# A change to a kernel

A Trainium2 kernel in raw Bass. Each change is traced through the code before it is run; then its result is given, and at the end why.

## The inputs

From the reference program:

~~~python
kernel_name = 'mk_cond_resid_d2_seqx_r2_54c91c'
~~~

The reference program's inputs, by name, type and shape:

~~~text
x: float32 [8, 1024, 512]
itok_B_0_8: int32 [8]
itok_B_0_63: int32 [8]
L0_cond_W1: float32 [10, 512, 128]
L0_cond_b1: float32 [10, 128]
L0_cond_W2: float32 [10, 128, 512]
L0_cond_b2: float32 [10, 512]
L0_cond_gamma: float32 [10, 512]
L0_cond_beta: float32 [10, 512]
L1_cond_W: float32 [64, 512, 512]
L1_cond_b: float32 [64, 512]
~~~

## The kernel

This version passes the check below. Parts that the changes do not touch are left out, as marked.

~~~python
from contextlib import ExitStack
import concourse.bass as bass
from concourse import mybir
P = 128
def cond_resid_kernel(nc, x_rows, x_cols, l0_ids, l1_ids, w1_all, w2_all, b2_all, b1_cols,
                      ln_cols, w_all, b_cols, out_cols):
    f32, f32r, i32 = mybir.dt.float32, mybir.dt.float32r, mybir.dt.int32
    ALU = mybir.AluOpType
    ACT = mybir.ActivationFunctionType
    ds = bass.ds
    SAMPLES = l0_ids.shape[1]
    D = x_rows.shape[1]
    A = w1_all.shape[1]
    KC = D // P
    BLOCK = KC
    NB = BLOCK * P
    TILES = x_rows.shape[0] // P
    PER = TILES // SAMPLES
    BLOCKS = TILES // BLOCK
    assert A == P and NB == 512 and D == 512 and PER == 2 * BLOCK
    EPS = 1e-05
    LOAD_COLS, LOAD_ROWS = 10, 6
    XHI, XLO, UP = 7, 6, 5
    BIAS_ROWS = 3
    DOWN = 0
    NORM = -1
    OUT = -7
    FINISH = -8
    LAST = TILES - 1 - FINISH
    PLAIN_UP, PLAIN_DOWN = 2 * PER, PER
    OPEN = 11
    WARM_UPS = 20
    def there(i):
        return 0 <= i < TILES
    def w_part(s):
        m, part = s // PER, s % PER - (3 if s // PER == 0 else 2)
        return m, part if 0 <= m < SAMPLES and -1 <= part < KC else None
    def turned(s):
        first = {1: s - 5, 2: s - 4}.get(s % BLOCK, -1)
        return (first, first + 1) if there(first) else ()
    with ExitStack() as ctx:
        def sb(name, shape, dt=f32):
            return ctx.enter_context(nc.sbuf_tensor(name, shape, dt))
        def ps(name):
            return ctx.enter_context(nc.psum_tensor(name, [P, 512], f32))
        def sem(name):
            return ctx.enter_context(nc.semaphore(name))
        XC, XR, WR, OS = 16, 8, 8, 4
        xT = sb("xT", [P, XC, NB])
        xrow = sb("xrow", [P, XR, D])
        xT_hi = sb("xT_hi", [P, KC, NB], f32r)
        xT_lo = sb("xT_lo", [P, KC, NB], f32r)
        hT = sb("hT", [P, 2, NB])
        hT_hi = sb("hT_hi", [P, 2, NB], f32r)
        hT_lo = sb("hT_lo", [P, 2, NB], f32r)
        y = sb("y", [P, WR, D])
        x1T_hi = sb("x1T_hi", [P, WR, NB], f32r)
        x1T_lo = sb("x1T_lo", [P, WR, NB], f32r)
        out_sb = sb("out_sb", [P, OS, NB])
        w1 = sb("w1", [P, 2, KC, A])
        w2 = sb("w2", [P, 2, D])
        w = sb("w", [P, KC, D])
        w1_hi = sb("w1_hi", [P, 2, KC, A], f32r)
        w1_lo = sb("w1_lo", [P, 2, KC, A], f32r)
        w2_hi = sb("w2_hi", [P, 2, D], f32r)
        w2_lo = sb("w2_lo", [P, 2, D], f32r)
        w_hi = sb("w_hi", [P, 2, KC, D], f32r)
        w_lo = sb("w_lo", [P, 2, KC, D], f32r)
        b2_rows = sb("b2_rows", [P, 2, D])
        b1 = sb("b1", [P, SAMPLES])
# ... lines 71 to 85 left out
        h_ps = [ps(f"h_ps{k}") for k in range(2)]
        down_ps = [ps(f"down_ps{k}") for k in range(2)]
        turn_ps = [ps(f"turn_ps{k}") for k in range(2)]
# ... lines 89 to 95 left out
        w1_first_in = [sem(f"w1_first_in{k}") for k in range(KC)]
        w1_in = [sem(f"w1_in{k}") for k in range(2)]
# ... lines 98 to 100 left out
        gamma_beta_in = [sem(f"gamma_beta_in{m}") for m in range(SAMPLES)]
        b_in = [sem(f"b_in{m}") for m in range(SAMPLES)]
        up_done, down_done, turn_done, out_done = (sem(n) for n in ("up_done", "down_done", "turn_done", "out_done"))
        xhi_done, xlo_done = sem("xhi_done"), sem("xlo_done")
        relu_done, hhi_done, hlo_done = sem("relu_done"), sem("hhi_done"), sem("hlo_done")
        rowbias_done, y_done = sem("rowbias_done"), sem("y_done")
        stats_done, mean_var_done, std_done, rstd0_done, newton_done, rstd_done, shift_done, norm_done = (
            sem(n) for n in ("stats_done", "mean_var_done", "std_done", "rstd0_done", "newton_done", "rstd_done",
                             "shift_done", "norm_done"))
        merge_done, x1hi_done, x1lo_done, final_done = (
            sem(n) for n in ("merge_done", "x1hi_done", "x1lo_done", "final_done"))
        w1hi_done, w1lo_done, w2hi_done, w2lo_done, diag_done, whi_done, wlo_done = (
            sem(n) for n in ("w1hi_done", "w1lo_done", "w2hi_done", "w2lo_done", "diag_done", "whi_done", "wlo_done"))
        ident_zero, ident_done, eps_done = (sem(n) for n in ("ident_zero", "ident_done", "eps_done"))
        def wait_cols(engine, i):
            if i < KC:
                engine.wait_ge(first_cols_in[i], 16)
            else:
                pair, slots = i // 2, XC // 2
                before = 0 if pair % slots < KC // 2 else 1
                engine.wait_ge(cols_in[pair % slots], 16 * (pair // slots + before))
        block = ctx.enter_context(nc.Block())
        @block.sync
        def _(sp):
            row0 = {0: sp.value_load(l0_ids[0:1, 0:1], min_val=0, max_val=w1_all.shape[0] // D - 1)}
            row1 = {}
            def l0_row(m, rows):
                if m not in row0:
                    if m == 1:
                        sp.wait_ge(ids0_in, 16)
                    row0[m] = sp.value_load(ids0[0:1, m:m + 1], min_val=0, max_val=w1_all.shape[0] // D - 1)
                return sp.snap(row0[m] * rows)
            def l1_row(m, rows):
                if m not in row1:
                    if m == 0:
                        sp.wait_ge(ids1_in, 16)
                    row1[m] = sp.value_load(ids1[0:1, m:m + 1], min_val=0, max_val=w_all.shape[0] // D - 1)
                return sp.snap(row1[m] * rows)
            def load_w1(m):
                row = l0_row(m, D)
                if 2 <= m < 4:
                    sp.wait_ge(up_done, PER * (m - 1))
                if m >= 4:
                    sp.wait_ge(w1lo_done, m - 3)
                sp.dma_start(w1[:, m % 2], w1_all[ds(row, D), :].rearrange("(k p) a -> p k a", p=P)
                             ).then_inc(w1_in[m % 2], 16)
            def load_first_w1(k):
                row = l0_row(0, D)
                sp.dma_start(w1[:, 0, k], w1_all[ds(row + k * P, P), :]).then_inc(w1_first_in[k], 16)
            def load_w2(m):
                row = l0_row(m, A)
                if m == 2:
                    sp.wait_ge(down_done, PER)
                if m >= 3:
                    sp.wait_ge(w2lo_done, m - 2)
                sp.dma_start(w2[:, m % 2], w2_all[ds(row, A), :]).then_inc(w2_in[m % 2], 16)
            def load_w(m):
                row = l1_row(m, D)
                if m >= 1:
                    sp.wait_ge(wlo_done, KC * m)
                sp.dma_start(w[:], w_all[ds(row, D), :].rearrange("(k p) n -> p k n", p=P)).then_inc(w_in, 16)
            def load_b1(m):
                row = l0_row(m, P)
                sp.dma_start(b1[:, m:m + 1], b1_cols[ds(row, P), :]).then_inc(b1_in[m], 16)
            def load_b2(m):
                row = l0_row(m, 1)
                if m >= 2:
                    sp.wait_ge(rowbias_done, PER * (m - 1))
                sp.dma_start(b2_rows[:, m % 2, :], b2_all[ds(row, 1), :].to_broadcast([P, D])
                             ).then_inc(b2_in[m % 2], 16)
            def load_gamma_beta(m):
                row = l0_row(m, P)
                sp.dma_start(gamma_beta[:, m, :], ln_cols[ds(row, P), :]).then_inc(gamma_beta_in[m], 16)
            def load_b(m):
                row = l1_row(m, P)
                sp.dma_start(b[:, m, :], b_cols[ds(row, P), :]).then_inc(b_in[m], 16)
            def load_cols(i):
                m, half, k = i // PER, (i // BLOCK) % 2, i % KC
                if i >= XC:
                    sp.wait_ge(merge_done, i + 2 - XC)
                sp.dma_start(xT[:, i % XC:i % XC + 2, :],
                             x_cols[m * D + k * P:m * D + (k + 2) * P, half * NB:(half + 1) * NB]
                             .rearrange("(c p) n -> p c n", p=P)).then_inc(cols_in[i // 2 % (XC // 2)], 16)
            def load_rows(i):
                if i >= XR:
                    sp.wait_ge(y_done, i + 2 - XR)
                sp.dma_start(xrow[:, i % XR:i % XR + 2, :],
                             x_rows[i * P:(i + 2) * P, :].rearrange("(t p) d -> p t d", p=P)
                             ).then_inc(rows_in[i // 2 % (XR // 2)], 16)
            def store(i):
                m, half, k = i // PER, (i // BLOCK) % 2, i % KC
                sp.wait_ge(final_done, i + 1)
                sp.dma_start(out_cols[m * D + k * P:m * D + (k + 1) * P, half * NB:(half + 1) * NB],
                             out_sb[:, i % OS, :]).then_inc(stored[i % OS], 16)
            def opening():
                load_first_w1(0)
                load_first_w1(1)
                load_b1(0)
                load_b2(0)
                load_first_w1(2)
                load_first_w1(3)
                load_rows(0)
                load_w2(0)
                load_rows(2)
                load_w(0)
                load_cols(4)
                load_w1(1)
                load_cols(6)
                load_w2(1)
                load_cols(8)
                load_rows(4)
                load_b(0)
                load_gamma_beta(0)
                load_cols(10)
                load_rows(6)
                load_cols(12)
                load_b1(1)
                load_w1(2)
                load_b2(1)
                load_cols(14)
                load_rows(8)
                load_gamma_beta(1)
            def step(s):
                if s % 2 == 0 and XC <= s + LOAD_COLS < TILES:
                    load_cols(s + LOAD_COLS)
                if (s + 12) % PER == 0 and 3 <= (s + 12) // PER < SAMPLES:
                    load_w1((s + 12) // PER)
                if (s + 9) % PER == 0 and 2 <= (s + 9) // PER < SAMPLES:
                    load_w2((s + 9) // PER)
                    load_b1((s + 9) // PER)
                if (s + 8) % PER == 0 and 2 <= (s + 8) // PER < SAMPLES:
                    load_b2((s + 8) // PER)
                if (s + 3) % PER == 0 and 2 <= (s + 3) // PER < SAMPLES:
                    load_gamma_beta((s + 3) // PER)
                if s % 2 == 0 and there(s + LOAD_ROWS):
                    load_rows(s + LOAD_ROWS)
                if (s + 1) % PER == 0 and 1 <= (s + 1) // PER < SAMPLES:
                    load_w((s + 1) // PER)
                if s % PER == 2 and PER <= s < TILES:
                    load_b(s // PER)
                if there(s + FINISH):
                    store(s + FINISH)
            opening()
            for s in range(4, LAST + 1):
                step(s)
            for k in range(OS):
                sp.wait_ge(stored[k], 16 * (TILES // OS))
        @block.scalar
        def _(act):
            def load_first_cols(k):
                nc.scalar.dma_start(xT[:, k, :], x_cols[k * P:(k + 1) * P, 0:NB]).then_inc(first_cols_in[k], 16)
            def load_ids():
                nc.scalar.dma_start(ids0[:], l0_ids).then_inc(ids0_in, 16)
                nc.scalar.dma_start(ids1[:], l1_ids).then_inc(ids1_in, 16)
            def load_table():
                act.wait_ge(eps_done, 1)
                nc.scalar.activation(table[:], eps[:], ACT.Sqrt)
            def x_hi(i):
                wait_cols(act, i)
                if i >= PLAIN_UP + KC:
                    act.wait_ge(up_done, i - KC + 1)
                nc.scalar.copy(xT_hi[:, i % KC, :], xT[:, i % XC, :]).then_inc(xhi_done, 1)
            def w1_high(m):
                act.wait_ge(w1_in[m % 2], 16 * ((m + 1) // 2))
                if m >= 4:
                    act.wait_ge(up_done, PER * (m - 1))
                nc.scalar.copy(w1_hi[:, m % 2], w1[:, m % 2]).then_inc(w1hi_done, 1)
            def w2_high(m):
                act.wait_ge(w2_in[m % 2], 16 * (m // 2 + 1))
                if m >= 3:
                    act.wait_ge(down_done, PER * (m - 1))
                nc.scalar.copy(w2_hi[:, m % 2], w2[:, m % 2]).then_inc(w2hi_done, 1)
            def w_high(m, k):
                act.wait_ge(diag_done, m + 1)
                if m >= 2:
                    act.wait_ge(out_done, PER * (m - 1))
                nc.scalar.copy(w_hi[:, m % 2, k], w[:, k]).then_inc(whi_done, 1)
            def relu(blk):
                m = blk // 2
                act.wait_ge(up_done, BLOCK * (blk + 1))
                if blk % 2 == 0:
                    act.wait_ge(b1_in[m], 16)
                if 2 <= blk < 4:
                    act.wait_ge(down_done, BLOCK * (blk - 1))
                if blk >= 4:
                    act.wait_ge(hlo_done, blk - 3)
                nc.scalar.activation(hT[:, blk % 2, :], h_ps[blk % 2][:], ACT.Relu, bias=b1[:, m:m + 1]
                                     ).then_inc(relu_done, 1)
            def h_high(blk):
                act.wait_ge(relu_done, blk + 1)
                if blk >= 4:
                    act.wait_ge(down_done, BLOCK * (blk - 1))
                nc.scalar.copy(hT_hi[:, blk % 2, :], hT[:, blk % 2, :]).then_inc(hhi_done, 1)
            def standard(i):
                r = i % WR
                act.wait_ge(mean_var_done, i + 1)
                nc.scalar.activation(std[:, r:r + 1], mean_var[:, r, 1:2], ACT.Sqrt, bias=eps[:]
                                     ).then_inc(std_done, 1)
            def normalise(i):
                r = slice(i % WR, i % WR + 1)
                act.wait_ge(shift_done, i + 1)
                nc.scalar.activation(y[:, i % WR, :], y[:, i % WR, :], ACT.Identity, bias=shift[:, r],
                                     scale=rstd[:, r]).then_inc(norm_done, 1)
            def x1_high(i):
                beta = KC + i % KC
                act.wait_ge(merge_done, i + 1)
                if i >= WR:
                    act.wait_ge(out_done, BLOCK * (i // BLOCK - 1))
                nc.scalar.activation(x1T_hi[:, i % WR, :], turn_ps[i % 2][:], ACT.Identity,
                                     bias=gamma_beta[:, i // PER, beta:beta + 1]).then_inc(x1hi_done, 1)
            def finish(i):
                act.wait_ge(out_done, i + 1)
                if i % PER == 0:
                    act.wait_ge(b_in[i // PER], 16)
                if i >= OS:
                    act.wait_ge(stored[i % OS], 16 * (i // OS))
                nc.scalar.activation(out_sb[:, i % OS, :], out_ps[i % 2][:], ACT.Identity,
                                     bias=b[:, i // PER, i % KC:i % KC + 1]).then_inc(final_done, 1)
            def opening():
                for k in range(KC):
                    load_first_cols(k)
                load_ids()
                load_table()
                relu(0)
                standard(0)
                standard(1)
                standard(2)
                w_high(0, 0)
                normalise(0)
                w_high(0, 1)
                standard(3)
                w_high(0, 2)
                normalise(1)
                normalise(2)
                w2_high(1)
                normalise(3)
                relu(1)
                x1_high(0)
                x1_high(1)
                w_high(0, 3)
                x1_high(2)
                relu(2)
                x1_high(3)
                standard(4)
                h_high(2)
                w1_high(2)
                standard(5)
                finish(0)
                standard(6)
                normalise(4)
                standard(7)
                normalise(5)
                normalise(6)
                normalise(7)
                finish(1)
                x_hi(16)
                x1_high(4)
                x1_high(5)
                standard(8)
                standard(9)
                x1_high(6)
                x_hi(17)
                w_high(1, 0)
                x1_high(7)
                relu(3)
                finish(2)
                standard(10)
                normalise(8)
                h_high(3)
                normalise(9)
            def step(s):
                for i in turned(s):
                    x1_high(i)
                if there(s + FINISH):
                    finish(s + FINISH)
                if (s + UP) % BLOCK == BLOCK - 1 and there(s + UP):
                    relu((s + UP) // BLOCK)
                if there(s + XHI):
                    x_hi(s + XHI)
                if (s + UP) % BLOCK == BLOCK - 1 and there(s + UP):
                    h_high((s + UP) // BLOCK)
                if there(s + NORM):
                    normalise(s + NORM)
                m, part = s // PER, s % PER
                if part == 0 and m + 1 < SAMPLES:
                    w1_high(m + 1)
                if part == 4 and m + 1 < SAMPLES:
                    w2_high(m + 1)
                m, k = w_part(s)
                if k is not None and k >= 0:
                    w_high(m, k)
                if there(s + DOWN):
                    standard(s + DOWN)
# ... lines 394 to 397 left out
        def _(dve):
            nc.vector.memset(eps[:], EPS).then_inc(eps_done, 1)
            def add_rows(i):
                dve.wait_ge(down_done, i + 1)
                dve.wait_ge(rowbias_done, i + 1)
                if i >= WR:
                    dve.wait_ge(turn_done, BLOCK * (i // BLOCK - 1))
                nc.vector.tensor_tensor(y[:, i % WR, :], down_ps[i % 2][:], xrow[:, i % XR, :], ALU.add
                                        ).then_inc(y_done, 1)
            def statistics(i):
                dve.wait_ge(y_done, i + 1)
                nc.vector.bn_stats(stats[:, i % WR, :], y[:, i % WR, :]).then_inc(stats_done, 1)
            def mean_variance(i):
                dve.wait_ge(stats_done, i + 1)
                nc.vector.bn_aggr(mean_var[:, i % WR, :], stats[:, i % WR, :]).then_inc(mean_var_done, 1)
            def rstd_start(i):
                r = slice(i % WR, i % WR + 1)
                dve.wait_ge(std_done, i + 1)
                nc.vector.tensor_scalar(neg_half_var[:, r], mean_var[:, i % WR, 1:2], -0.5, -0.5 * EPS,
                                        ALU.mult, ALU.add)
                nc.vector.reciprocal(rstd0[:, r], std[:, r]).then_inc(rstd0_done, 1)
            def rstd_newton(i):
                r = slice(i % WR, i % WR + 1)
                dve.wait_ge(rstd0_done, i + 1)
                nc.vector.tensor_scalar(newton[:, r], neg_half_var[:, r], rstd0[:, r], rstd0[:, r],
                                        ALU.mult, ALU.mult).then_inc(newton_done, 1)
            def rstd_end(i):
                r = slice(i % WR, i % WR + 1)
                dve.wait_ge(newton_done, i + 1)
                nc.vector.tensor_scalar(rstd[:, r], newton[:, r], 1.5, rstd0[:, r], ALU.add, ALU.mult
                                        ).then_inc(rstd_done, 1)
            def mean_shift(i):
                r = slice(i % WR, i % WR + 1)
                dve.wait_ge(rstd_done, i + 1)
                nc.vector.tensor_scalar(shift[:, r], mean_var[:, i % WR, 0:1], rstd[:, r], -1.0,
                                        ALU.mult, ALU.mult).then_inc(shift_done, 1)
            def merge(i):
                gamma = i % KC
                dve.wait_ge(turn_done, i + 1)
                if i % PER == 0:
                    dve.wait_ge(gamma_beta_in[i // PER], 16)
                nc.vector.scalar_tensor_tensor(turn_ps[i % 2][:], turn_ps[i % 2][:],
                                               gamma_beta[:, i // PER, gamma:gamma + 1],
                                               xT[:, i % XC, :], ALU.mult, ALU.add).then_inc(merge_done, 1)
            def x1_low(i):
                beta = KC + i % KC
                dve.wait_ge(x1hi_done, i + 1)
                nc.vector.scalar_tensor_tensor(x1T_lo[:, i % WR, :], turn_ps[i % 2][:],
                                               gamma_beta[:, i // PER, beta:beta + 1],
                                               x1T_hi[:, i % WR, :].bitcast(f32),
                                               ALU.add, ALU.subtract).then_inc(x1lo_done, 1)
            def opening():
                add_rows(0)
# ... lines 451 to 535 left out
                mean_shift(9)
                mean_variance(10)
                x1_low(7)
            def step(s):
                tiles = turned(s)
                if tiles:
                    for i in tiles:
                        merge(i)
                    if there(s + NORM):
                        rstd_start(s + NORM)
                        rstd_newton(s + NORM)
                    if there(s + DOWN):
                        add_rows(s + DOWN)
                    if there(s + NORM):
                        rstd_end(s + NORM)
                    for i in tiles:
                        x1_low(i)
                    if there(s + NORM):
                        mean_shift(s + NORM)
                    if there(s + DOWN):
                        statistics(s + DOWN)
                    if there(s + DOWN):
                        mean_variance(s + DOWN)
                    return
                if there(s + DOWN) and s % BLOCK != 0:
                    add_rows(s + DOWN)
                if there(s + NORM):
                    rstd_start(s + NORM)
                    rstd_newton(s + NORM)
                if there(s + NORM):
                    rstd_end(s + NORM)
                    mean_shift(s + NORM)
                if there(s + DOWN) and s % BLOCK == 0:
                    add_rows(s + DOWN)
                if there(s + DOWN):
                    statistics(s + DOWN)
                    mean_variance(s + DOWN)
            opening()
            for s in range(OPEN, LAST + 1):
                step(s)
        @block.gpsimd
        def _(pool):
            nc.gpsimd.memset(ident[:], 0.0).then_inc(ident_zero, 1)
            pool.wait_ge(ident_zero, 1)
            nc.gpsimd.affine_select(out=ident[:], in_=ident[:], compare_op=ALU.not_equal, fill=1.0, base=0,
                                    pattern=[[-1, P]], channel_multiplier=1).then_inc(ident_done, 1)
            def bias_rows(i):
                m = i // PER
                pool.wait_ge(rows_in[i // 2 % (XR // 2)], 16 * (i // XR + 1))
                if i % PER == 0:
                    pool.wait_ge(b2_in[m % 2], 16 * (m // 2 + 1))
                nc.gpsimd.tensor_tensor(xrow[:, i % XR, :], xrow[:, i % XR, :], b2_rows[:, m % 2, :],
                                        ALU.add).then_inc(rowbias_done, 1)
            def x_lo(i):
                pool.wait_ge(xhi_done, i - PLAIN_UP + 1)
                nc.gpsimd.tensor_tensor(xT_lo[:, i % KC, :], xT[:, i % XC, :],
                                        xT_hi[:, i % KC, :].bitcast(f32), ALU.subtract).then_inc(xlo_done, 1)
            def h_low(blk):
                pool.wait_ge(hhi_done, blk - 1)
                nc.gpsimd.tensor_tensor(hT_lo[:, blk % 2, :], hT[:, blk % 2, :],
                                        hT_hi[:, blk % 2, :].bitcast(f32), ALU.subtract).then_inc(hlo_done, 1)
            def w1_low(m):
                pool.wait_ge(w1hi_done, m - 1)
                nc.gpsimd.tensor_tensor(w1_lo[:, m % 2], w1[:, m % 2], w1_hi[:, m % 2].bitcast(f32),
                                        ALU.subtract).then_inc(w1lo_done, 1)
            def w2_low(m):
                pool.wait_ge(w2hi_done, m)
                nc.gpsimd.tensor_tensor(w2_lo[:, m % 2], w2[:, m % 2], w2_hi[:, m % 2].bitcast(f32),
                                        ALU.subtract).then_inc(w2lo_done, 1)
            def w_diagonal(m):
                pool.wait_ge(w_in, 16 * (m + 1))
                diagonal = w[:].rearrange("p k (j c) -> p (k j) c", c=P)[:, 0:KC * KC:KC + 1, :]
                nc.gpsimd.tensor_tensor(diagonal, diagonal, ident[:].unsqueeze(1).to_broadcast([P, KC, P]),
                                        ALU.add).then_inc(diag_done, 1)
            def w_low(m, k):
                pool.wait_ge(whi_done, KC * m + k + 1)
                nc.gpsimd.tensor_tensor(w_lo[:, m % 2, k], w[:, k], w_hi[:, m % 2, k].bitcast(f32),
                                        ALU.subtract).then_inc(wlo_done, 1)
            def opening():
                bias_rows(0)
                bias_rows(1)
                bias_rows(2)
                bias_rows(3)
                w_diagonal(0)
                w_low(0, 0)
                w_low(0, 1)
                w_low(0, 2)
                bias_rows(4)
                bias_rows(5)
                bias_rows(6)
                w_low(0, 3)
                bias_rows(7)
                h_low(2)
                w2_low(1)
                bias_rows(8)
                w1_low(2)
                bias_rows(9)
                bias_rows(10)
                bias_rows(11)
                x_lo(16)
                w_diagonal(1)
                bias_rows(12)
                x_lo(17)
                bias_rows(13)
                h_low(3)
                w_low(1, 0)
            def step(s):
                if OPEN + XLO < s + XLO < TILES:
                    x_lo(s + XLO)
                if there(s + BIAS_ROWS):
                    bias_rows(s + BIAS_ROWS)
                if (s + UP) % BLOCK == BLOCK - 1 and there(s + UP):
                    h_low((s + UP) // BLOCK)
                m, part = s // PER, s % PER
                if part == 0 and m + 1 < SAMPLES:
                    w1_low(m + 1)
                if part == 4 and m + 1 < SAMPLES:
                    w2_low(m + 1)
                m, k = w_part(s)
                if k == -1:
                    w_diagonal(m)
                elif k is not None:
                    w_low(m, k)
            pool.wait_ge(ident_done, 1)
            opening()
            for s in range(OPEN, TILES):
                step(s)
        @block.tensor
        def _(pe):
            def product(out, terms, first=True, last=True):
                for n, (lhsT, rhs) in enumerate(terms):
                    mm = nc.tensor.matmul(out, lhsT, rhs, start=first and n == 0,
                                          stop=last and n == len(terms) - 1)
                return mm
            def up(i):
                k, blk, m = i % KC, i // BLOCK, i // PER
                if i < PLAIN_UP:
                    wait_cols(pe, i)
                    if i < KC:
                        pe.wait_ge(w1_first_in[k], 16)
                    if i == PER:
                        pe.wait_ge(w1_in[1], 16)
                else:
                    pe.wait_ge(xlo_done, i - PLAIN_UP + 1)
                    if i % PER == 0:
                        pe.wait_ge(w1lo_done, m - 1)
                if k == 0 and blk >= 2:
                    pe.wait_ge(relu_done, blk - 1)
                if i < PLAIN_UP:
                    terms = [(w1[:, m, k], xT[:, i % XC, :])]
                else:
                    hi, lo = w1_hi[:, m % 2, k], w1_lo[:, m % 2, k]
                    terms = [(hi, xT_hi[:, k]), (lo, xT_hi[:, k]), (hi, xT_lo[:, k])]
                product(h_ps[blk % 2][:], terms, first=k == 0, last=k == KC - 1).then_inc(up_done, 1)
            def down(i):
                blk, m = i // BLOCK, i // PER
                rows = slice((i % BLOCK) * P, (i % BLOCK + 1) * P)
                if i < PLAIN_DOWN:
                    if i % BLOCK == 0:
                        pe.wait_ge(relu_done, blk + 1)
                    if i == 0:
                        pe.wait_ge(w2_in[0], 16)
                else:
                    if i % BLOCK == 0:
                        pe.wait_ge(hlo_done, blk - 1)
                    if i % PER == 0:
                        pe.wait_ge(w2lo_done, m)
                if i >= 2:
                    pe.wait_ge(y_done, i - 1)
                if i < PLAIN_DOWN:
                    terms = [(hT[:, blk % 2, rows], w2[:, 0, :])]
                else:
                    hi, lo = hT_hi[:, blk % 2, rows], hT_lo[:, blk % 2, rows]
                    terms = [(hi, w2_hi[:, m % 2]), (hi, w2_lo[:, m % 2]), (lo, w2_hi[:, m % 2])]
                product(down_ps[i % 2][:], terms).then_inc(down_done, 1)
            def turn(i):
                k, blk = i % KC, i // BLOCK
                if k == 0:
                    pe.wait_ge(norm_done, BLOCK * (blk + 1))
                if i >= 2 and i % 2 == 0:
                    pe.wait_ge(x1lo_done, i)
                for t in range(BLOCK):
                    mm = nc.tensor.transpose(turn_ps[i % 2][:, t * P:(t + 1) * P],
                                             y[:, (blk * BLOCK + t) % WR, k * P:(k + 1) * P], ident[:])
                mm.then_inc(turn_done, 1)
            def out(i):
                j, blk, m = i % KC, i // BLOCK, i // PER
                if i % PER == 0:
                    pe.wait_ge(wlo_done, KC * (m + 1))
                if j == 0:
                    pe.wait_ge(x1lo_done, BLOCK * (blk + 1))
                if i >= 2:
                    pe.wait_ge(final_done, i - 1)
                cols = slice(j * P, (j + 1) * P)
                terms = []
                for k in range(KC):
                    hi, lo = w_hi[:, m % 2, k, cols], w_lo[:, m % 2, k, cols]
                    x1 = (blk * BLOCK + k) % WR
                    terms += [(hi, x1T_hi[:, x1]), (lo, x1T_hi[:, x1]), (hi, x1T_lo[:, x1])]
                product(out_ps[i % 2][:], terms).then_inc(out_done, 1)
            def opening():
                for i in range(BLOCK):
                    up(i)
                down(0)
                down(1)
                down(2)
                down(3)
                up(4)
                up(5)
                up(6)
                up(7)
                up(8)
                up(9)
                turn(0)
                turn(1)
                down(4)
                down(5)
                up(10)
                down(6)
                turn(2)
                turn(3)
                up(11)
                up(12)
                up(13)
                down(7)
                out(0)
                down(8)
                up(14)
                down(9)
                out(1)
                turn(4)
                turn(5)
                up(15)
                out(2)
                turn(6)
                turn(7)
                down(10)
                out(3)
            def step(s):
                for i in turned(s):
                    turn(i)
                if there(s + DOWN):
                    down(s + DOWN)
                if there(s + UP):
                    up(s + UP)
                if there(s + OUT):
                    out(s + OUT)
            pe.wait_ge(ident_done, 1)
            for _ in range(WARM_UPS):
                nc.tensor.matmul(turn_ps[0][:, :P], ident[:], ident[:], start=True, stop=True)
# ... lines 786 to 788 left out
def kernel(x, itok_B_0_8, itok_B_0_63, L0_cond_W1, L0_cond_b1, L0_cond_W2, L0_cond_b2, L0_cond_gamma,
# ... lines 790 to 794 left out
    S, R, D = x.shape
    def columns(a):
        a = np.asarray(a)
        return a.reshape(a.shape[0], -1, P).transpose(0, 2, 1).reshape(a.shape[0] * P, -1)
    arrays = {
        "x_rows": x.reshape(S * R, D),
        "x_cols": x.transpose(0, 2, 1).reshape(S * D, R),
        "l0_ids": np.asarray(itok_B_0_8).reshape(1, S),
        "l1_ids": np.asarray(itok_B_0_63).reshape(1, S),
# ... lines 804 to 813 left out
    args = [nc.dram_tensor(n, a.shape, mybir.dt.from_np(a.dtype), kind="ExternalInput").ap()
            for n, a in arrays.items()]
    out = nc.dram_tensor("out_cols", (S * D, R), mybir.dt.float32, kind="ExternalOutput").ap()
# ... lines 817 to 821 left out
~~~

## The check

Each version is built for the chip and then run in the instruction-level simulator with its race detector on. The run must end, and the outputs must be finite and agree with the reference within bounds. A version can fail by a data race, a semaphore race, a deadlock, NaN or inf, wrong values, a read of memory that it has not written, or a refusal by the build. The simulator fills memory that was never written with NaN and refuses most reads of bytes that still belong to an earlier tile.

## Change 1, to the kernel above

~~~diff
--- before.py
+++ after.py
@@ -19,15 +19,16 @@
     BLOCKS = TILES // BLOCK
     assert A == P and NB == 512 and D == 512 and PER == 2 * BLOCK
     EPS = 1e-05
-    LOAD_COLS, LOAD_ROWS = 10, 6
-    XHI, XLO, UP = 7, 6, 5
+    LOAD_COLS, LOAD_ROWS = 8, 6
+    UP = 5
     BIAS_ROWS = 3
     DOWN = 0
     NORM = -1
-    OUT = -7
-    FINISH = -8
-    LAST = TILES - 1 - FINISH
-    PLAIN_UP, PLAIN_DOWN = 2 * PER, PER
+    OUT = -9
+    LAST = TILES - OUT
+    PLAIN_DOWN = PER
+    SQUARED = 2 * BLOCK
+    Q = 32
     OPEN = 11
     WARM_UPS = 20
     def there(i):
@@ -35,9 +36,15 @@
     def w_part(s):
         m, part = s // PER, s % PER - (3 if s // PER == 0 else 2)
         return m, part if 0 <= m < SAMPLES and -1 <= part < KC else None
-    def turned(s):
-        first = {1: s - 5, 2: s - 4}.get(s % BLOCK, -1)
-        return (first, first + 1) if there(first) else ()
+    def merged(s):
+        first = {3: s - 7, 0: s - 6}.get(s % BLOCK, -1)
+        return (first, first + 1) if first >= SQUARED and there(first) else ()
+    def out_of(s):
+        i = {7: 0, 8: 1, 9: 2, 10: 3, 11: 4, 12: 5, 13: -1, 14: 6, 15: -1, 16: 7}.get(s, s + OUT)
+        return i if there(i) else None
+    def moved(s):
+        blk = (s - 5) // BLOCK
+        return blk if s % BLOCK == 1 and SQUARED <= blk * BLOCK < TILES else None
     with ExitStack() as ctx:
         def sb(name, shape, dt=f32):
             return ctx.enter_context(nc.sbuf_tensor(name, shape, dt))
@@ -48,20 +55,18 @@
         XC, XR, WR, OS = 16, 8, 8, 4
         xT = sb("xT", [P, XC, NB])
         xrow = sb("xrow", [P, XR, D])
-        xT_hi = sb("xT_hi", [P, KC, NB], f32r)
-        xT_lo = sb("xT_lo", [P, KC, NB], f32r)
         hT = sb("hT", [P, 2, NB])
         hT_hi = sb("hT_hi", [P, 2, NB], f32r)
         hT_lo = sb("hT_lo", [P, 2, NB], f32r)
         y = sb("y", [P, WR, D])
+        squares = sb("squares", [P, 2, D // Q, P])
+        normT = sb("normT", [P, KC, NB])
         x1T_hi = sb("x1T_hi", [P, WR, NB], f32r)
         x1T_lo = sb("x1T_lo", [P, WR, NB], f32r)
         out_sb = sb("out_sb", [P, OS, NB])
         w1 = sb("w1", [P, 2, KC, A])
         w2 = sb("w2", [P, 2, D])
         w = sb("w", [P, KC, D])
-        w1_hi = sb("w1_hi", [P, 2, KC, A], f32r)
-        w1_lo = sb("w1_lo", [P, 2, KC, A], f32r)
         w2_hi = sb("w2_hi", [P, 2, D], f32r)
         w2_lo = sb("w2_lo", [P, 2, D], f32r)
         w_hi = sb("w_hi", [P, 2, KC, D], f32r)
@@ -101,7 +106,8 @@
         gamma_beta_in = [sem(f"gamma_beta_in{m}") for m in range(SAMPLES)]
         b_in = [sem(f"b_in{m}") for m in range(SAMPLES)]
         up_done, down_done, turn_done, out_done = (sem(n) for n in ("up_done", "down_done", "turn_done", "out_done"))
-        xhi_done, xlo_done = sem("xhi_done"), sem("xlo_done")
+        square_done = sem("square_done")
+        moved_in = [sem(f"moved_in{q}") for q in range(KC)]
         relu_done, hhi_done, hlo_done = sem("relu_done"), sem("hhi_done"), sem("hlo_done")
         rowbias_done, y_done = sem("rowbias_done"), sem("y_done")
         stats_done, mean_var_done, std_done, rstd0_done, newton_done, rstd_done, shift_done, norm_done = (
@@ -109,8 +115,8 @@
                              "shift_done", "norm_done"))
         merge_done, x1hi_done, x1lo_done, final_done = (
             sem(n) for n in ("merge_done", "x1hi_done", "x1lo_done", "final_done"))
-        w1hi_done, w1lo_done, w2hi_done, w2lo_done, diag_done, whi_done, wlo_done = (
-            sem(n) for n in ("w1hi_done", "w1lo_done", "w2hi_done", "w2lo_done", "diag_done", "whi_done", "wlo_done"))
+        w2hi_done, w2lo_done, diag_done, whi_done, wlo_done = (
+            sem(n) for n in ("w2hi_done", "w2lo_done", "diag_done", "whi_done", "wlo_done"))
         ident_zero, ident_done, eps_done = (sem(n) for n in ("ident_zero", "ident_done", "eps_done"))
         def wait_cols(engine, i):
             if i < KC:
@@ -138,10 +144,8 @@
                 return sp.snap(row1[m] * rows)
             def load_w1(m):
                 row = l0_row(m, D)
-                if 2 <= m < 4:
+                if m >= 2:
                     sp.wait_ge(up_done, PER * (m - 1))
-                if m >= 4:
-                    sp.wait_ge(w1lo_done, m - 3)
                 sp.dma_start(w1[:, m % 2], w1_all[ds(row, D), :].rearrange("(k p) a -> p k a", p=P)
                              ).then_inc(w1_in[m % 2], 16)
             def load_first_w1(k):
@@ -192,6 +196,13 @@
                 sp.wait_ge(final_done, i + 1)
                 sp.dma_start(out_cols[m * D + k * P:m * D + (k + 1) * P, half * NB:(half + 1) * NB],
                              out_sb[:, i % OS, :]).then_inc(stored[i % OS], 16)
+            def move(blk):
+                sp.wait_ge(square_done, BLOCK * (blk + 1) - SQUARED)
+                sp.wait_ge(merge_done, BLOCK * blk)
+                for q in range(KC):
+                    for j in range(KC):
+                        source = squares[Q * q:Q * (q + 1), blk % 2].rearrange("a (k j) r -> a k j r", j=KC)[:, :, j, :]
+                        sp.dma_start(normT[Q * j:Q * (j + 1), :, q * P:(q + 1) * P], source).then_inc(moved_in[q], 16)
             def opening():
                 load_first_w1(0)
                 load_first_w1(1)
@@ -221,6 +232,8 @@
                 load_rows(8)
                 load_gamma_beta(1)
             def step(s):
+                if moved(s) is not None:
+                    move(moved(s))
                 if s % 2 == 0 and XC <= s + LOAD_COLS < TILES:
                     load_cols(s + LOAD_COLS)
                 if (s + 12) % PER == 0 and 3 <= (s + 12) // PER < SAMPLES:
@@ -238,8 +251,8 @@
                     load_w((s + 1) // PER)
                 if s % PER == 2 and PER <= s < TILES:
                     load_b(s // PER)
-                if there(s + FINISH):
-                    store(s + FINISH)
+                if s >= 8 and out_of(s - 1) is not None:
+                    store(out_of(s - 1))
             opening()
             for s in range(4, LAST + 1):
                 step(s)
@@ -255,16 +268,6 @@
             def load_table():
                 act.wait_ge(eps_done, 1)
                 nc.scalar.activation(table[:], eps[:], ACT.Sqrt)
-            def x_hi(i):
-                wait_cols(act, i)
-                if i >= PLAIN_UP + KC:
-                    act.wait_ge(up_done, i - KC + 1)
-                nc.scalar.copy(xT_hi[:, i % KC, :], xT[:, i % XC, :]).then_inc(xhi_done, 1)
-            def w1_high(m):
-                act.wait_ge(w1_in[m % 2], 16 * ((m + 1) // 2))
-                if m >= 4:
-                    act.wait_ge(up_done, PER * (m - 1))
-                nc.scalar.copy(w1_hi[:, m % 2], w1[:, m % 2]).then_inc(w1hi_done, 1)
             def w2_high(m):
                 act.wait_ge(w2_in[m % 2], 16 * (m // 2 + 1))
                 if m >= 3:
@@ -284,8 +287,11 @@
                     act.wait_ge(down_done, BLOCK * (blk - 1))
                 if blk >= 4:
                     act.wait_ge(hlo_done, blk - 3)
-                nc.scalar.activation(hT[:, blk % 2, :], h_ps[blk % 2][:], ACT.Relu, bias=b1[:, m:m + 1]
-                                     ).then_inc(relu_done, 1)
+                by_tile, by_column = hT[:, blk % 2, :], h_ps[blk % 2][:]
+                if blk * BLOCK >= SQUARED:
+                    by_tile = by_tile.rearrange("a (t q r) -> a q t r", t=BLOCK, q=KC)
+                    by_column = by_column.rearrange("a (q t r) -> a q t r", q=KC, t=BLOCK)
+                nc.scalar.activation(by_tile, by_column, ACT.Relu, bias=b1[:, m:m + 1]).then_inc(relu_done, 1)
             def h_high(blk):
                 act.wait_ge(relu_done, blk + 1)
                 if blk >= 4:
@@ -343,7 +349,6 @@
                 x1_high(3)
                 standard(4)
                 h_high(2)
-                w1_high(2)
                 standard(5)
                 finish(0)
                 standard(6)
@@ -353,13 +358,11 @@
                 normalise(6)
                 normalise(7)
                 finish(1)
-                x_hi(16)
                 x1_high(4)
                 x1_high(5)
                 standard(8)
                 standard(9)
                 x1_high(6)
-                x_hi(17)
                 w_high(1, 0)
                 x1_high(7)
                 relu(3)
@@ -369,21 +372,17 @@
                 h_high(3)
                 normalise(9)
             def step(s):
-                for i in turned(s):
-                    x1_high(i)
-                if there(s + FINISH):
-                    finish(s + FINISH)
+                if out_of(s - 1) is not None:
+                    finish(out_of(s - 1))
+                if there(s + NORM):
+                    normalise(s + NORM)
                 if (s + UP) % BLOCK == BLOCK - 1 and there(s + UP):
                     relu((s + UP) // BLOCK)
-                if there(s + XHI):
-                    x_hi(s + XHI)
+                for i in merged(s):
+                    x1_high(i)
                 if (s + UP) % BLOCK == BLOCK - 1 and there(s + UP):
                     h_high((s + UP) // BLOCK)
-                if there(s + NORM):
-                    normalise(s + NORM)
                 m, part = s // PER, s % PER
-                if part == 0 and m + 1 < SAMPLES:
-                    w1_high(m + 1)
                 if part == 4 and m + 1 < SAMPLES:
                     w2_high(m + 1)
                 m, k = w_part(s)
@@ -400,8 +399,10 @@
             def add_rows(i):
                 dve.wait_ge(down_done, i + 1)
                 dve.wait_ge(rowbias_done, i + 1)
-                if i >= WR:
+                if WR <= i < WR + SQUARED:
                     dve.wait_ge(turn_done, BLOCK * (i // BLOCK - 1))
+                if i >= WR + SQUARED:
+                    dve.wait_ge(square_done, i - WR - SQUARED + 1)
                 nc.vector.tensor_tensor(y[:, i % WR, :], down_ps[i % 2][:], xrow[:, i % XR, :], ALU.add
                                         ).then_inc(y_done, 1)
             def statistics(i):
@@ -431,12 +432,23 @@
                 dve.wait_ge(rstd_done, i + 1)
                 nc.vector.tensor_scalar(shift[:, r], mean_var[:, i % WR, 0:1], rstd[:, r], -1.0,
                                         ALU.mult, ALU.mult).then_inc(shift_done, 1)
+            def square(i):
+                blk, t = i // BLOCK, i % BLOCK
+                dve.wait_ge(norm_done, i + 1)
+                nc.vector.transpose(squares[:, blk % 2, :, t * Q:(t + 1) * Q], y[:, i % WR, :]).then_inc(square_done, 1)
             def merge(i):
-                gamma = i % KC
-                dve.wait_ge(turn_done, i + 1)
+                gamma, blk = i % KC, i // BLOCK
+                if i < SQUARED:
+                    dve.wait_ge(turn_done, i + 1)
+                else:
+                    dve.wait_ge(x1lo_done, i - 1)
+                    if i % BLOCK == 0:
+                        for q in range(KC):
+                            dve.wait_ge(moved_in[q], 16 * KC * (blk + 1 - SQUARED // BLOCK))
                 if i % PER == 0:
                     dve.wait_ge(gamma_beta_in[i // PER], 16)
-                nc.vector.scalar_tensor_tensor(turn_ps[i % 2][:], turn_ps[i % 2][:],
+                normed = turn_ps[i % 2][:] if i < SQUARED else normT[:, i % KC, :]
+                nc.vector.scalar_tensor_tensor(turn_ps[i % 2][:], normed,
                                                gamma_beta[:, i // PER, gamma:gamma + 1],
                                                xT[:, i % XC, :], ALU.mult, ALU.add).then_inc(merge_done, 1)
             def x1_low(i):
@@ -536,40 +548,26 @@
                 mean_shift(9)
                 mean_variance(10)
                 x1_low(7)
+                square(8)
+                square(9)
             def step(s):
-                tiles = turned(s)
-                if tiles:
-                    for i in tiles:
-                        merge(i)
-                    if there(s + NORM):
-                        rstd_start(s + NORM)
-                        rstd_newton(s + NORM)
-                    if there(s + DOWN):
-                        add_rows(s + DOWN)
-                    if there(s + NORM):
-                        rstd_end(s + NORM)
-                    for i in tiles:
-                        x1_low(i)
-                    if there(s + NORM):
-                        mean_shift(s + NORM)
-                    if there(s + DOWN):
-                        statistics(s + DOWN)
-                    if there(s + DOWN):
-                        mean_variance(s + DOWN)
-                    return
-                if there(s + DOWN) and s % BLOCK != 0:
-                    add_rows(s + DOWN)
                 if there(s + NORM):
                     rstd_start(s + NORM)
                     rstd_newton(s + NORM)
+                if there(s + DOWN):
+                    add_rows(s + DOWN)
                 if there(s + NORM):
                     rstd_end(s + NORM)
                     mean_shift(s + NORM)
-                if there(s + DOWN) and s % BLOCK == 0:
-                    add_rows(s + DOWN)
+                for i in merged(s):
+                    merge(i)
                 if there(s + DOWN):
                     statistics(s + DOWN)
                     mean_variance(s + DOWN)
+                for i in merged(s):
+                    x1_low(i)
+                if there(s + NORM):
+                    square(s + NORM)
             opening()
             for s in range(OPEN, LAST + 1):
                 step(s)
@@ -586,18 +584,10 @@
                     pool.wait_ge(b2_in[m % 2], 16 * (m // 2 + 1))
                 nc.gpsimd.tensor_tensor(xrow[:, i % XR, :], xrow[:, i % XR, :], b2_rows[:, m % 2, :],
                                         ALU.add).then_inc(rowbias_done, 1)
-            def x_lo(i):
-                pool.wait_ge(xhi_done, i - PLAIN_UP + 1)
-                nc.gpsimd.tensor_tensor(xT_lo[:, i % KC, :], xT[:, i % XC, :],
-                                        xT_hi[:, i % KC, :].bitcast(f32), ALU.subtract).then_inc(xlo_done, 1)
             def h_low(blk):
                 pool.wait_ge(hhi_done, blk - 1)
                 nc.gpsimd.tensor_tensor(hT_lo[:, blk % 2, :], hT[:, blk % 2, :],
                                         hT_hi[:, blk % 2, :].bitcast(f32), ALU.subtract).then_inc(hlo_done, 1)
-            def w1_low(m):
-                pool.wait_ge(w1hi_done, m - 1)
-                nc.gpsimd.tensor_tensor(w1_lo[:, m % 2], w1[:, m % 2], w1_hi[:, m % 2].bitcast(f32),
-                                        ALU.subtract).then_inc(w1lo_done, 1)
             def w2_low(m):
                 pool.wait_ge(w2hi_done, m)
                 nc.gpsimd.tensor_tensor(w2_lo[:, m % 2], w2[:, m % 2], w2_hi[:, m % 2].bitcast(f32),
@@ -628,27 +618,20 @@
                 h_low(2)
                 w2_low(1)
                 bias_rows(8)
-                w1_low(2)
                 bias_rows(9)
                 bias_rows(10)
                 bias_rows(11)
-                x_lo(16)
                 w_diagonal(1)
                 bias_rows(12)
-                x_lo(17)
                 bias_rows(13)
                 h_low(3)
                 w_low(1, 0)
             def step(s):
-                if OPEN + XLO < s + XLO < TILES:
-                    x_lo(s + XLO)
                 if there(s + BIAS_ROWS):
                     bias_rows(s + BIAS_ROWS)
                 if (s + UP) % BLOCK == BLOCK - 1 and there(s + UP):
                     h_low((s + UP) // BLOCK)
                 m, part = s // PER, s % PER
-                if part == 0 and m + 1 < SAMPLES:
-                    w1_low(m + 1)
                 if part == 4 and m + 1 < SAMPLES:
                     w2_low(m + 1)
                 m, k = w_part(s)
@@ -669,24 +652,15 @@
                 return mm
             def up(i):
                 k, blk, m = i % KC, i // BLOCK, i // PER
-                if i < PLAIN_UP:
-                    wait_cols(pe, i)
-                    if i < KC:
-                        pe.wait_ge(w1_first_in[k], 16)
-                    if i == PER:
-                        pe.wait_ge(w1_in[1], 16)
-                else:
-                    pe.wait_ge(xlo_done, i - PLAIN_UP + 1)
-                    if i % PER == 0:
-                        pe.wait_ge(w1lo_done, m - 1)
+                wait_cols(pe, i)
+                if i < KC:
+                    pe.wait_ge(w1_first_in[k], 16)
+                if i % PER == 0 and m >= 1:
+                    pe.wait_ge(w1_in[m % 2], 16 * ((m + 1) // 2))
                 if k == 0 and blk >= 2:
                     pe.wait_ge(relu_done, blk - 1)
-                if i < PLAIN_UP:
-                    terms = [(w1[:, m, k], xT[:, i % XC, :])]
-                else:
-                    hi, lo = w1_hi[:, m % 2, k], w1_lo[:, m % 2, k]
-                    terms = [(hi, xT_hi[:, k]), (lo, xT_hi[:, k]), (hi, xT_lo[:, k])]
-                product(h_ps[blk % 2][:], terms, first=k == 0, last=k == KC - 1).then_inc(up_done, 1)
+                product(h_ps[blk % 2][:], [(w1[:, m % 2, k], xT[:, i % XC, :])], first=k == 0, last=k == KC - 1
+                        ).then_inc(up_done, 1)
             def down(i):
                 blk, m = i // BLOCK, i // PER
                 rows = slice((i % BLOCK) * P, (i % BLOCK + 1) * P)
@@ -772,14 +746,12 @@
                 down(10)
                 out(3)
             def step(s):
-                for i in turned(s):
-                    turn(i)
                 if there(s + DOWN):
                     down(s + DOWN)
                 if there(s + UP):
                     up(s + UP)
-                if there(s + OUT):
-                    out(s + OUT)
+                if out_of(s) is not None:
+                    out(out_of(s))
             pe.wait_ge(ident_done, 1)
             for _ in range(WARM_UPS):
                 nc.tensor.matmul(turn_ps[0][:, :P], ident[:], ident[:], start=True, stop=True)
@@ -796,8 +768,9 @@
     def columns(a):
         a = np.asarray(a)
         return a.reshape(a.shape[0], -1, P).transpose(0, 2, 1).reshape(a.shape[0] * P, -1)
+    by_square = x.reshape(S * R // 512, 4, 4, 32, D).transpose(0, 2, 1, 3, 4).reshape(S * R, D)
     arrays = {
-        "x_rows": x.reshape(S * R, D),
+        "x_rows": np.concatenate([x.reshape(S * R, D)[:2 * 512], by_square[2 * 512:]]),
         "x_cols": x.transpose(0, 2, 1).reshape(S * D, R),
         "l0_ids": np.asarray(itok_B_0_8).reshape(1, S),
         "l1_ids": np.asarray(itok_B_0_63).reshape(1, S),
~~~

### Trace

**Step 1, the hunks.**
- Constants: XHI, XLO, FINISH, PLAIN_UP leave; LOAD_COLS=8, OUT=-9, LAST=TILES+9, SQUARED=8, Q=32.
- Schedules: `turned` leaves; `merged`, `out_of`, `moved` come.
- Buffers: `xT_hi/lo`, `w1_hi/lo` leave; `squares` and `normT` come.
- Semaphores: xhi, xlo, w1hi, w1lo leave; `square_done` and four `moved_in` come.
- SP: `load_w1` waits, `move`, store timing.
- ScalarE: `x_hi`, `w1_high` leave; `relu` permutes columns; step reordered.
- VectorE: `add_rows` wait, `square`, `merge` source, step reordered.
- Pool: `x_lo`, `w1_low` leave.
- PE: `up` is always plain fp32; no `turn` after the opening.
- Host: `x_rows` is permuted from row 1024.

**Step 2, space and names.** Removed per partition: 8+8 KiB for xT_hi/lo and 4+4 KiB for w1_hi/lo, 24 KiB in all. Added: squares 2·16·128·4 = 16 KiB, normT 4·512·4 = 8 KiB. The sum is unchanged. No printed line still uses a removed name. The PE and ScalarE loop lines and part of VectorE's opening are left out.

**Step 3, does the permutation return each value to its place?** In `relu`, column q·128+t·32+r goes to position t·128+q·32+r for blk ≥ 2. The host does `reshape(...,4,4,32,D).transpose(0,2,1,3,4)`, so row t·128+q·32+r holds original row q·128+t·32+r, also from block 2 (1024 rows). `add_rows` thus adds matching rows. A VectorE transpose works in 32×32 blocks by the Trainium skill's vector page, so squares[32q+a, f, 32t+r] = y_t[32q+r, 32f+a]. `move` takes f=4k+j from partitions 32q.. and writes normT[32j+a, k, 128q+32t+r]. Feature 32f+a = 128k+32j+a is chunk k, partition 32j+a; column 128q+32t+r is the original column. That agrees with `xT[:, i % XC, :]` and gamma column k. The layout closes.

**Step 4, operand legality.** The relu views both have shape [128,4,4,32], with three free dimensions. `square` gives a [128,16,32] output for a [128,512] input, 512 elements each; whether the builder wants equal ranks the Trainium skill does not say. Both are fp32 in SBUF, multiples of 32 on each side. `merge` now has two SBUF inputs, both starting at partition 0, and writes fp32 to PSUM, which is allowed. The DMAs move [32,4,128] to [32,4,128], with partitions in dim 0 alone on both sides, as the DMA page demands.

**Step 5, can moved_in be met early?** Each block posts four DMAs of 16 per q. Merge of block 2 waits 16·4·1=64, block 3 waits 128. Before block 3's DMAs, `move(3)` waits merge_done ≥ 12, and merge(8) has already waited all four semaphores at 64. So no later increment can fill an earlier wait, and 64 needs every part of all four.

**Step 6, overwriting squares and normT.** `square(i)` waits only norm_done. Does something cover the DMA reads of slot blk%2? Square of block 4 starts at s=17 with tile 16; merge(8) at s=15 on the same engine waited for move(2). In general merges of blk-2 begin at s=4blk-1 and squares of blk at 4blk+1. Covered. normT is rewritten after merge_done ≥ 4blk, so all its readers are finished. First read: move(2) at s=13 waits square_done ≥ 4, which is squares 8 to 11; 8 and 9 are in the opening, 10 and 11 in steps 11 and 12. All 512 columns are written.

**Step 7, y ring.** add_rows(8..11) waits turn_done 4, 12..15 waits 8, and the opening issues turns 0 to 7. add_rows(16) waits square_done ≥ 1, which is square(8), itself after normalise(8). add_rows(TILES-1) needs square(TILES-9). No reader is missed.

**Step 8, turn_ps.** merge(8) waits x1lo_done ≥ 7, so x1_low(6) has read bank 0, and it waited for x1_high(6). merge(9) waits 8. After that merges i and i+1 fill the two banks, x1_high waits each merge, x1_low waits each x1_high. PE no longer touches these banks after turn(7), whose merges are done. No two engines meet in one bank.

**Step 9, xT and w1 now read directly by PE.** load_cols(16) moves to s=8, exactly the first with s+8 ≥ 16, and waits merge_done ≥ 2. Is up(i)'s read finished when merge(i) is? For i ≥ 8, merge ← moved_in ← squares ← normalise ← down of that block ← relu ← all its up's. Yes. up(16) at PE step 11 waits cols_in[0] ≥ 16, the first increment on that semaphore. w1: m=2 waits w1_in[0] ≥ 16 (load 2 only, as load 0 used w1_first_in), m=3 waits w1_in[1] ≥ 32, m=4 waits w1_in[0] ≥ 32. `load_w1(m)` waits up_done ≥ 8(m-1), the end of m-2's use.

**Step 10, indices of out, finish and store.** PE opening ends at out(3); steps 11, 12, 14, 16 give 4, 5, 6, 7; 13 and 15 give -1, so None; step 17 gives 8. ScalarE opening ends at finish(2); step 11 uses out_of(10)=3. SP starts with store(0) at s=8. The last out is at s=TILES+8, its finish and store at LAST=TILES+9. Every index appears once.

**Step 11, deadlock.** At step s VectorE needs down(s) and std(s-1); mean_shift(s-1) comes before merges; ScalarE does normalise(s-1) before x1_high; square(s-1) is last. At s=15 add_rows(15), mean_shift(14), merges 8 and 9 (SP's move at 13), then ScalarE's x1_high, then x1_low. standard(15) waits mean_var, issued before x1_low. SP's move at s=13 waits square(11) from step 12 and nothing later; load_cols(24) at s=16 waits merge_done ≥ 10 from step 15. up(20) at PE step 15 needs SP's s=12. out(8) at 17 needs x1_low(11) from step 16 and finish(6) from 15; out(9) at 18 needs finish(7), which is at step 17. At the end, move of the last block is at TILES+1 and its merges at TILES+3 and TILES+4, within LAST. All waits point backwards or to the same step in an acyclic order.

**Step 12, x1T, w_hi and tails.** x1_high(12) at s=19 waits out_done ≥ 8, and out(7) is issued at step 16. w_high(2,0) at s=18 waits the same value. w_low of sample m ends at 8m+5, before out(8m) at 8m+9. finish(8) at 18 waits stored[0] ≥ 32, with store(4) at SP 12. The Pool loop ends at TILES-1, which still covers every bias row, h_low and w_low. relu for blk ≥ 4 waits h_low(blk-2), count blk-3, so hT is free.

**Step 13, weighing.** No ordering or value fault was found. The riskiest new access is the overwriting of `squares` under the DMA reads, closed by `dve.wait_ge(moved_in[q], ...)` two steps earlier on the same engine. What remains is the builder's view of the rank difference in `nc.vector.transpose` and the unseen lines. The forecast is a pass.

Verdict before the run: it passes the check (chance of passing: 82 in 100).

### Result

The version passed the check.

## Why change 1 passed

A near version deadlocked:

~~~text
DeadlockException: Deadlock detected!
simulate(): machine quiescent with 26 timeline(s) still parked — deadlock:
  core 0 I-1176: parked on SemWait { wait: SyncWait { sync_type: semaphore, id: 117, ant_name: Some("stored1"), wait_mode: sem_ge_imm, wait_value: Some(16), wait_reg: None }, receive_overhead_ns: 8 }
  core 0 I-2165: parked on SemWait { wait: SyncWait { sync_type: semaphore, id: 178, ant_name: Some("norm_done"), wait_mode: sem_ge_imm, wait_value: Some(13), wait_reg: None }, receive_overhead_ns: 7 }
[cut]
~~~

From that version to this one:

~~~diff
--- before.py
+++ after.py
@@ -41,5 +41,5 @@
         return (first, first + 1) if first >= SQUARED and there(first) else ()
     def out_of(s):
-        i = {10: 3, 11: 4, 12: 5, 13: -1, 14: 6, 15: -1, 16: 7}.get(s, s + OUT)
+        i = {7: 0, 8: 1, 9: 2, 10: 3, 11: 4, 12: 5, 13: -1, 14: 6, 15: -1, 16: 7}.get(s, s + OUT)
         return i if there(i) else None
     def moved(s):
~~~

The place most easily broken is the link between output slots and stores. SP now stores by `if s >= 8 and out_of(s - 1) is not None`, while the first outputs come from hand-written openings. The entries `7: 0, 8: 1, 9: 2` in `out_of` give SP store(0), store(1) and store(2) at s = 8, 9 and 10; s = 11 gives store(3).

Without them, out_of(7) = -2 and out_of(8) = -1 become None, and out_of(9) = 9 - 9 = 0. SP issues store(0) at s = 10 and store(3) at s = 11; store(1) and store(2) never occur. ScalarE reaches finish(5) in step 13, where `act.wait_ge(stored[i % OS], 16 * (i // OS))` asks for stored[1] ≥ 16. The next increment of that semaphore is store(5), which waits for final_done ≥ 6, raised by finish(5) itself. This is the parked "stored1" wait of 16. In the same ScalarE step normalise(12) stands after finish(5), so square(12) on VectorE stays at norm_done ≥ 13, the second parked wait.

The rule comes from the code: every slot reuse needs its earlier store issued. PE and ScalarE loops first look up out_of(11) and out_of(10), so the missing keys affect SP alone.

On a chip. No chip run of this version is shown, and a pass in the simulator leaves that open.

The trace in hindsight. The deciding step is step 10. It runs SP from store(0) at s = 8, the openings' out(3) and finish(2), and the later lookups; recounted, each index occurs once on each engine. It leaves the waits of finish(4) to finish(7) on `stored` unsaid, and step 12 takes up only finish(8), correctly at 32. Steps 6, 9 and 11 recount right: move(2) at s = 13, merge(8) at 15, square(16) at 17, load_cols(24) at 16.

Steps 10 and 11 lean on left-out lines for the ScalarE and PE loop bounds. The result settles for the checker the doubt of step 4 on the ranks in `nc.vector.transpose`.

To carry over. When a store schedule is rewritten as a table shared by engines with different hand-written openings, list the indices each engine really issues, and match every slot-reuse wait to a store that does not itself depend on that wait.
